# A change to a kernel

A Trainium2 kernel in raw Bass. Each change is traced through the code before it is run; then its result is given, and at the end why.

## The inputs

The reference program's inputs, by name, type and shape:

~~~text
x: float32 [6250, 256]
src: int32 [106250]
dst: int32 [106250]
edge_type_11: int32 [106250]
L0_gnn_weight: float32 [256, 256]
L0_gnn_bias: float32 [256]
L0_gnn_alpha: float32 [11, 1]
L0_mix_Wqkv: float32 [256, 768]
L0_mix_Wout: float32 [256, 256]
L0_mix_gamma: float32 [256]
L0_ffn_sW1: float32 [256, 256]
L0_ffn_sb1: float32 [256]
L0_ffn_sW2: float32 [256, 128]
L0_ffn_sb2: float32 [128]
L0_ffn_sW3: float32 [128, 256]
L0_ffn_sb3: float32 [256]
L0_ffn_eW1: float32 [4, 256, 128]
L0_ffn_eb1: float32 [4, 128]
L0_ffn_eW2: float32 [4, 128, 64]
L0_ffn_eb2: float32 [4, 64]
L0_ffn_eW3: float32 [4, 64, 256]
L0_ffn_eb3: float32 [4, 256]
L0_ffn_gW: float32 [256, 4]
L0_ffn_gb: float32 [4]
~~~

## The kernel

This version passes the check below. Parts that the changes do not touch are left out, as marked.

~~~python
from contextlib import ExitStack
import concourse.bass as bass
from concourse import mybir
F32 = mybir.dt.float32
I32 = mybir.dt.int32
ALU = mybir.AluOpType
ACT = mybir.ActivationFunctionType
AX = mybir.AxisListType
P = 128
EPS = 1e-5
HEADS = 8
COL_SHIFT, ROW_SHIFT, ID_BITS, REL_MASK = 4, 17, 13, 15
ID_MASK = (1 << ID_BITS) - 1
BIAS = 1 << 30
PAD_ROW = 8000
class Tally:
    def __init__(self, eng, sem):
        self.eng, self.sem, self.count, self.marks = eng, sem, 0, 0
    def mark(self, ins):
        ins.then_inc(self.sem, 1)
        self.count = self.count + 1
        self.marks += 1
    def settle(self):
        self.eng.wait_ge(self.sem, self.count)
class FinalUnits:
    def __init__(self, nc, eng, half_rows, unit_rows, units):
        self.nc, self.eng, self.half_rows = nc, eng, half_rows
        self.unit_rows, self.units = unit_rows, units
        self.begun = eng.alloc_register(f"units_begun_{eng.engine.name}")
        eng.reg_mov(self.begun, 0)
    def next(self):
        return self.eng.snap(self.begun, min_val=0, max_val=self.units - 1)
    def left(self):
        return self.eng.If(self.eng.snap(self.begun, min_val=0, max_val=self.units) < self.units)
    def run_left(self, unit):
        steps = 5
        with self.eng.Fori(0, self.units // steps):
            with self.left():
                with self.eng.Fori(0, steps):
                    with self.left():
                        unit(self.next())
    def begin(self):
        self.eng.reg_add(self.begun, self.begun, 1)
    def due(self, i):
        _, rows = self.nc.values_load_multi_w_load_instructions(
            self.half_rows[0:1, bass.ds(i * 2 - 1, 1)], engines=[self.eng.engine], min_val=0,
            max_val=self.unit_rows * self.units - 1,
            skip_runtime_bounds_check_because="clamped to the last node when unpacked, and rows are not negative")
        n = self.eng.snap(self.begun, min_val=0, max_val=self.units)
        return self.eng.If(n * self.unit_rows + (self.unit_rows - 1) < rows[0])
def either(eng, tallies, case, one, other):
    at = [(t.count, t.marks) for t in tallies]
    with eng.If(case):
        one()
    ends = [t.marks for t in tallies]
    for t, (count, marks) in zip(tallies, at):
        t.count, t.marks = count, marks
    with eng.Else():
        other()
    assert ends == [t.marks for t in tallies]
def repeat(eng, tally, body, first, end):
    start = tally.count
    body(first, False)
    per = tally.count - start
    with eng.Fori(first + 1, end) as i:
        if per:
            tally.count = i * per + (start - first * per)
        body(i, True)
    tally.count = start + per * (end - first)
def program(nc, x, src, dst, edge_type, gnn_w, gnn_b, alpha, wqkv, wout, gamma,
            sw1, sb1, sw2, sb2, sw3, sb3, ew1, eb1, ew2, eb2, ew3, eb3, gw, gb, out):
    N, D = x.shape
    E = src.shape[0]
    R = alpha.shape[0]
    K2 = D // P
    U = 125
    UNITS = N // U
    PAIRS = UNITS // 2
    DH = D // HEADS
    SCALE = float(DH) ** -0.5
    NE, EH1, EH2 = ew1.shape[0], ew1.shape[2], ew2.shape[2]
    assert N % (2 * U) == 0 and D == 256 and E % U == 0 and N < PAD_ROW < 1 << ID_BITS
    ECOLS = E // U
    NCOLS = N // U
    MSGS = 2 * E + N
    BITS = (MSGS - 1).bit_length()
    COLS = (1 << BITS) // P
    BLOCKS = COLS // P
    TILES = -(-MSGS // P)
    RING = 16
    HALF = RING // 2
    WINDOW = 64
    PAIR_ACC = 2
    BODIES = -(-TILES // RING)
    HALF_ACC = RING + 1
    BODY_ACC = 2 * HALF_ACC
    TILE_END = BODIES * RING + 1
    WIDE = -(-(N + P) // D) * D
    CHUNK = 10
    CHUNKS = UNITS // CHUNK
    GROUP = CHUNK // 2
    assert UNITS % CHUNK == 0 and UNITS * D <= K2 * WIDE and 4 * PAIRS < BODIES
    GT0 = D + U
    with ExitStack() as ctx:
        def sb(name, shape, dt=F32):
            return ctx.enter_context(nc.sbuf_tensor(name, shape, dt))
        def sem(name):
            return ctx.enter_context(nc.semaphore(name))
        ctx.enter_context(nc.allow_non_contiguous_dma(reason="bias columns of a few hundred elements"))
        xn_dram = nc.dram_tensor("xn_dram", (N, D), F32).ap()
        xnt_dram = nc.dram_tensor("xnt_dram", (P, UNITS, K2 * U), F32).ap()
        xb_dram = nc.dram_tensor("xb_dram", (N, D), F32).ap()
        base_dram = nc.dram_tensor("base_dram", (N, D), F32).ap()
        bank = [ctx.enter_context(nc.psum_tensor(f"bank{i}", [P, 512], F32)) for i in range(8)]
        wqkv_s = sb("wqkv_s", [P, K2, 3 * D])
# ... lines 116 to 123 left out
        gw_s = sb("gw_s", [P, K2, NE])
# ... lines 125 to 131 left out
        gb_b = sb("gb_b", [P, NE])
# ... lines 133 to 139 left out
        before = sb("before", [P, NE, NE])
# ... lines 141 to 148 left out
        xnt = sb("xnt", [P, 2, K2, U])
        t0 = sb("t0", [P, 2, D])
# ... lines 151 to 165 left out
        t3t = sb("t3t", [P, 2, K2, U])
# ... lines 167 to 221 left out
        q_q, q_sub, q_exp, q_norm, q_tr, q_trc, q_o, q_var, q_rstd, q_ln, q_base = (sem(n) for n in (
            "q_q", "q_shifted", "q_exp", "q_softmax", "q_transposed", "q_t", "q_mix", "q_var", "q_rstd",
            "q_layernorm", "q_base"))
# ... lines 225 to 250 left out
        NW = 20
# ... lines 252 to 285 left out
            def rows_of(u):
                return u * U if isinstance(u, int) else sp.snap(u * U)
            t = Tally(sp, s_order["sp"])
            def p1(c, warm):
                at = c * CHUNK if not warm else sp.snap(c * CHUNK)
                at5 = c * CHUNK + GROUP if not warm else sp.snap(c * CHUNK + GROUP)
                for g, a in ((0, at), (1, at5)):
                    sp.wait_ge(n_trc, c * CHUNK + GROUP * (g + 1))
                    sp.dma_start(xnt_dram[:, bass.ds(a, GROUP), :],
                                 xnt_ring[:, GROUP * g:GROUP * g + GROUP].rearrange("p m k n -> p m (k n)")
                                 ).then_inc(n_tstore[g], 16)
                sp.wait_ge(n_xn, c * CHUNK + CHUNK)
                sp.dma_start(xn_dram.rearrange("(u p) d -> p u d", p=U)[:, bass.ds(at, CHUNK), :],
                             x_all[0:U, bass.ds(at, CHUNK), :]).then_inc(n_store, 16)
            repeat(sp, t, p1, 0, CHUNKS)
            def xb(b, warm):
                at = [rows_of(2 * b + s) for s in range(2)]
                for s in range(2):
                    if warm:
                        sp.wait_ge(b_sum, 2 * b + s - 1)
                    sp.dma_start(xin[0:U, s], x[bass.ds(at[s], U), :]).then_inc(b_ld[s], 16)
                for s in range(2):
                    sp.wait_ge(b_sum, 2 * b + s + 1)
                    sp.dma_start(xb_dram[bass.ds(at[s], U), :], t2[0:U, s]).then_inc(b_st[s], 16)
# ... lines 310 to 313 left out
            def load_xnt(b, freed, count):
                at = 2 * b if isinstance(b, int) else sp.snap(2 * b)
                if count is not None:
                    sp.wait_ge(freed, count)
                sp.dma_start(xnt[:].rearrange("p s k n -> p s (k n)"),
                             xnt_dram[:, bass.ds(at, 2), :]).then_inc(s_tl, 16)
            def p2(b, warm):
                load_xnt(b, c_kv, 2 * b if warm else None)
            repeat(sp, t, p2, 0, PAIRS)
            load_xnt(0, c_kv, UNITS)
            def p3(b, warm):
                at = [rows_of(2 * b + s) for s in range(2)]
                if not isinstance(b, int) or b < PAIRS - 1:
                    load_xnt(b + 1, q_q, 2 * b + 2)
                for s in range(2):
                    if warm:
                        sp.wait_ge(q_base, 2 * b)
                    sp.dma_start(xin[0:U, s], xb_dram[bass.ds(at[s], U), :]).then_inc(s_xl[s], 16)
                for s in range(2):
                    sp.wait_ge(q_base, 2 * b + s + 1)
                    sp.dma_start(base_dram[bass.ds(at[s], U), :], t2[0:U, s]).then_inc(s_stored[s], 16)
# ... lines 335 to 340 left out
            def load_base(n):
                at = sp.snap(n * U)
                sp.wait_ge(q_base, n + UNITS)
                sp.dma_start(xin[0:U, 0], base_dram[bass.ds(at, U), :]).then_inc(s_xl[0], 16)
                final.begin()
# ... lines 346 to 352 left out
        def _(pool):
            t = Tally(pool, s_pl)
            t.mark(pool.memset(ident[:], 0.0))
            t.mark(pool.memset(ones[:], 1.0))
            t.mark(pool.memset(half_pow[:], -0.5))
            pool.memset(zeros[:], 0.0).then_inc(s_const, 1)
            t.mark(pool.memset(g5[:], 1.0))
            t.mark(pool.memset(before[:], 1.0))
            t.settle()
            pool.affine_select(out=ident[:], in_=ident[:], compare_op=ALU.not_equal, fill=1.0, base=0,
# ... lines 363 to 374 left out
            def xb(b, warm):
                for s in range(2):
                    if warm:
                        pool.wait_ge(b_st[s], 16 * b)
                    pool.wait_ge(b_ld[s], 16 * b + 16)
                    pool.tensor_tensor(t2[0:U, s], xin[0:U, s], gnnb_b[0:U], ALU.add).then_inc(b_sum, 1)
            repeat(pool, t, xb, 0, PAIRS)
            pool.wait_ge(n_store, 16 * CHUNKS)
# ... lines 383 to 387 left out
            def gathers(i, warm):
                for j in range(RING):
                    if j % HALF == 0:
                        t.settle()
                        pool.wait_ge(g_idx, 2 * i + j // HALF + 1)
                        t.mark(pool.tensor_tensor(carrier[0:1], half_pow[0:1], half_pow[0:1], ALU.add))
                    pool.indirect_dma_start(gath[:, j], None, xn_dram[:, :],
                                            bass.IndirectOffsetOnAxis(ap=cols[:, j:j + 1], axis=0)).then_inc(g_in[j], 16)
            repeat(pool, t, gathers, 0, BODIES)
        @block.scalar
        def _(act):
# ... lines 399 to 401 left out
            def p1(c, warm):
                for m in range(CHUNK + 1):
                    u = c * CHUNK + m
                    if m < CHUNK:
                        act.wait_ge(n_xn, u + 1)
                        if warm or m >= 2:
                            act.wait_ge(n_tr, u - 1)
                        act.copy(t0[0:U, m % 2], x_all[0:U, bass.ds(u, 1), :].rearrange("p a d -> p (a d)")
                                 ).then_inc(n_cp, 1)
                    if m >= 1:
# ... lines 412 to 429 left out
            def p2(b, warm):
                for s in range(2):
                    u = 2 * b + s
                    act.wait_ge(c_kv, u + 1)
                    if warm:
                        act.wait_ge(c_ctx, u - 1)
                    act.activation(t0[0:U, s], bank[4 + s][0:U, 0:D], ACT.Exp).then_inc(c_exp, 1)
                    act.copy(t1[0:U, s], bank[4 + s][0:U, D:2 * D]).then_inc(c_v, 1)
            repeat(act, t, p2, 0, PAIRS)
            def p3(b, warm):
                for s in range(2):
                    u = 2 * b + s
                    act.wait_ge(q_sub, u + 1)
                    if warm:
                        act.wait_ge(q_tr, u - 1)
                    for h in range(HEADS):
                        last = act.activation(t0[0:U, s, h * DH:(h + 1) * DH], bank[4 + s][0:U, h * DH:(h + 1) * DH],
                                              ACT.Exp, bias=head[0:U, s, 2, h:h + 1])
                    last.then_inc(q_exp, 1)
                for s in range(2):
                    u = 2 * b + s
                    act.wait_ge(q_tr, u + 1)
                    if warm:
                        act.wait_ge(q_o, u - 1)
                    act.copy(h1t[:, s], bank[4 + s][:, 0:K2 * U].rearrange("p (k n) -> p k n", k=K2)).then_inc(q_trc, 1)
            repeat(act, t, p3, 0, PAIRS)
            final = FinalUnits(nc, act, half_row, U, UNITS)
            def weights_out(n):
                act.wait_ge(f_gt, n)
                act.copy(g5t[:, 0], bank[5][0:NE + 1, GT0:GT0 + U]).then_inc(f_gtc, 1)
            def result_out(n):
                at = n * U - U if isinstance(n, int) else act.snap(nc.s_assert_within(n * U - U, 0, N - U))
                act.wait_ge(f_res, n)
                act.dma_start(out[bass.ds(at, U), :], t2[0:U, 0]).then_inc(s_stored[0], 16)
            def gate_part(n):
                act.wait_ge(f_zn, n)
                act.copy(t1[0:U, 1], t1[0:U, 0]).then_inc(f_keep, 1)
                act.wait_ge(f_2, n)
                act.activation(h2t[:, 0], bank[5][:, D:D + U], ACT.Relu, bias=sb2_s[:, 0:1]).then_inc(f_h2, 1)
                act.wait_ge(f_gl, n)
                act.activation(gs[0:U, 0, 1], gs[0:U, 0, 0], ACT.Exp).then_inc(f_ge, 1)
                act.wait_ge(f_p, n)
                act.activation(gs[0:U, 0, 4], gs[0:U, 0, 3], ACT.Exp).then_inc(f_pe, 1)
                weights_out(n)
            def unit(acc, n):
                act.wait_ge(g_acc, acc)
                act.copy(xnt[:, 0], agg[:, :, bass.ds(n * U, U)]).then_inc(f_ag, 1)
                with act.If(n > 0):
                    gate_part(n)
                act.wait_ge(f_tr, n + 1)
                act.copy(t3t[:, 0], bank[4][:, D:D + K2 * U].rearrange("p (k n) -> p k n", k=K2)).then_inc(f_znt, 1)
                act.wait_ge(f_h, n + 1)
                for k in range(K2):
# ... lines 483 to 491 left out
            with act.Fori(2 * PAIRS, BODIES) as i:
                with final.due(i):
                    n = final.next()
                    unit(BODY_ACC * i - HALF_ACC, n)
            final.run_left(lambda n: unit(BODY_ACC * BODIES, n))
            gate_part(UNITS)
            result_out(UNITS)
        @block.vector
        def _(dve):
            t = Tally(dve, s_v)
            def do(ins):
                t.mark(ins)
                t.settle()
            V = nc.vector
            dve.wait_ge(s_const, 7)
            dve.wait_ge(s_w, 16 * (NW + 1))
            for b in range(7):
                t.mark(V.tensor_scalar(bit_i[:, b:b + 1], iota_p[:], b, 1, ALU.logical_shift_right, ALU.bitwise_and))
            t.mark(V.memset(kmax[:], -3.0e38))
            t.mark(V.tensor_scalar(spread[:].rearrange("e q p -> e (q p)"),
                                   expert_i[:].rearrange("e q h g -> e (q h g)"), 0.0, None, ALU.is_equal))
            t.settle()
            do(V.tensor_scalar(sign[:], bit_i[:], -2.0, 1.0, ALU.mult, ALU.add))
            V.memset(ctx_t[:], 0.0).then_inc(s_constv, 1)
            dve.wait_ge(s_e, 48)
            A, B = sort_a, sort_b
            Ai, Bi = A[:].bitcast(I32), B[:].bitcast(I32)
            pad = BIAS | PAD_ROW << ROW_SHIFT | R
            t.mark(V.memset(Ai, pad))
            do(V.tensor_scalar(typ_s[0:U], typ_s[0:U], BIAS, None, ALU.bitwise_or))
            for row, col, c0 in ((src_s, dst_s, 0), (dst_s, src_s, ECOLS)):
                do(V.tensor_scalar(mid_s[0:U], col[0:U], COL_SHIFT, None, ALU.logical_shift_left))
                do(V.tensor_tensor(mid_s[0:U], mid_s[0:U], typ_s[0:U], ALU.bitwise_or))
                do(V.tensor_scalar(Ai[0:U, c0:c0 + ECOLS], row[0:U], ROW_SHIFT, None, ALU.logical_shift_left))
                do(V.tensor_tensor(Ai[0:U, c0:c0 + ECOLS], Ai[0:U, c0:c0 + ECOLS], mid_s[0:U], ALU.bitwise_or))
            own = Ai[0:U, 2 * ECOLS:2 * ECOLS + NCOLS]
            do(V.tensor_scalar(own, node_s[0:U], ROW_SHIFT, BIAS | R, ALU.logical_shift_left, ALU.bitwise_or))
            do(V.tensor_scalar(node_s[0:U], node_s[0:U], COL_SHIFT, None, ALU.logical_shift_left))
            do(V.tensor_tensor(own, own, node_s[0:U], ALU.bitwise_or))
            do(V.tensor_scalar(A[:], A[:], sign[:, 0:1], None, ALU.mult))
            buf = [A, B]
            at = 0
            nready = 0
            def compare(j, k, negated=False, ready=False):
                nonlocal at, nready
                todo = []
                def pick(y, x0, x1, op):
                    todo.append((y, x0, x1, op))
                a, o = buf[at], buf[1 - at]
                i = 1 << j
                if k is None:
                    va, vo = (z[:].rearrange("p (o t i) -> p o t i", t=2, i=i) for z in (a, o))
                    pick(vo[:, :, 0], va[:, :, 0], va[:, :, 1], ALU.min)
                    pick(vo[:, :, 1], va[:, :, 0], va[:, :, 1], ALU.max)
                else:
                    m = 1 << (k - j - 1)
                    va, vo = (z[:].rearrange("p (o d m t i) -> p o d m t i", d=2, m=m, t=2, i=i) for z in (a, o))
# ... lines 549 to 567 left out
            def turn():
                nonlocal at, nturn
                signs = turns[nturn][1]
                for q in range(2, 4):
                    dve.wait_ge(s_turn, 4 * nturn + q + 1)
                    for lo, hi, sc in signs[q]:
                        t.mark(V.tensor_scalar(buf[1 - at][:, lo:hi], bank[q][:, lo - 512 * q:hi - 512 * q], sc, None,
                                               ALU.mult))
                t.settle()
                nturn += 1
                dve.wait_ge(s_eva, 2 * nturn)
                at = 1 - at
# ... lines 580 to 596 left out
            do(V.scalar_tensor_tensor(var, var, 1.0 / D, dif, ALU.mult, ALU.add))
            V.tensor_scalar(var, var, EPS, None, ALU.add).then_inc(n_var, 1)
            dve.wait_ge(n_rstd, 1)
            KLAG = 4
            def p1(c, warm):
                for m in range(CHUNK + KLAG):
                    u = c * CHUNK + m
                    if m < CHUNK:
                        xu = x_all[0:U, bass.ds(u, 1)].rearrange("p a d -> p (a d)")
                        V.tensor_scalar(xu, xu, mean_all[0:U, bass.ds(u, 1)], rstd_all[0:U, bass.ds(u, 1)],
                                        ALU.subtract, ALU.mult).then_inc(n_xn, 1)
                    if m >= KLAG:
                        dve.wait_ge(n_kt, u - KLAG + 1)
                        dve.wait_ge(n_kmax, u - KLAG)
                        V.tensor_tensor(kmax[:], bank[3 + (m - KLAG) % 5][:, 0:K2 * U].rearrange("p (k n) -> p k n", k=K2),
                                        kmax[:], ALU.max).then_inc(n_kmax, 1)
            repeat(dve, t, p1, 0, CHUNKS)
            dve.wait_ge(n_kmax, UNITS)
            do(V.tensor_reduce(nkmax[:], kmax[:], AX.X, ALU.max))
            V.tensor_scalar(nkmax[:], nkmax[:], -1.0, None, ALU.mult).then_inc(m_neg, 1)
            for k in range(8, BITS + 1):
                turn()
# ... lines 619 to 625 left out
            S, T = buf[at], buf[1 - at]
# ... lines 627 to 634 left out
            do(V.tensor_tensor(pairs[:, :, 0], pairs[:, :, 0], pairs[:, :, 1], ALU.max))
            do(V.tensor_scalar(wide[:], pairs[:, :, 0], float(WINDOW), None, ALU.is_ge))
            dve.wait_ge(n_zero, 1)
            for s in range(2):
                dve.wait_ge(n_tstore[s], 16 * CHUNKS)
            tmp = gath_flat[:, 0:COLS]
            for r in range(R):
                if r == 0:
                    do(V.tensor_scalar(wgt[:], Ti, 0.0, alpha_b[:, 0:1], ALU.is_equal, ALU.mult))
                else:
                    do(V.tensor_scalar(tmp, Ti, float(r), alpha_b[:, r:r + 1], ALU.is_equal, ALU.mult))
                    do(V.tensor_tensor(wgt[:], wgt[:], tmp, ALU.add))
            def unpack_cols(tile0, j0):
                V.tensor_scalar(cols[:, j0:j0 + HALF], Si[:, bass.ds(tile0, HALF)], COL_SHIFT, ID_MASK,
                                ALU.logical_shift_right, ALU.bitwise_and).then_inc(g_idx, 1)
            unpack_cols(0, 0)
            unpack_cols(HALF, HALF)
            def rows_from(table, at, count):
                _, vals = nc.values_load_multi_w_load_instructions(
                    table[0:1, bass.ds(at, count)], engines=[dve.engine], min_val=0, max_val=N - 1,
                    skip_runtime_bounds_check_because="clamped to the last node when unpacked, and rows are not negative")
                return vals
            def one_hot(i, j, r0, width):
                tile = RING * i + j
                V.tensor_scalar(hot[:, j, 0:width], nodes[:, bass.ds(r0, width)], row_f[:, bass.ds(tile, 1)],
                                wgt[:, bass.ds(tile, 1)], ALU.is_equal, ALU.mult).then_inc(g_hot, 1)
            def add_window(b, r0, width):
                window = agg[:, :, bass.ds(r0, width)]
                return V.tensor_tensor(window, bank[b][:, 0:K2 * width].rearrange("p (k n) -> p k n", k=K2), window,
                                       ALU.add)
            def accumulate_half(i, half, r0):
                dve.wait_ge(g_mm, RING * i + HALF * (half + 1))
                if half or not isinstance(i, int) or i > 0:
                    dve.wait_ge(g_acc, BODY_ACC * i + HALF_ACC * half)
                add_window(half, r0, WINDOW).then_inc(g_acc, HALF_ACC)
            def narrow_body(i, started, beside):
                rows = rows_from(half_row, 2 * i - 1 if started else 2 * i, 3 if started else 2)
                for j in range(RING):
                    if j == PAIR_ACC and started:
                        accumulate_half(i - 1, 1, rows[0])
                        unpack_cols(RING * i + HALF, HALF)
                    if j == HALF + PAIR_ACC:
                        accumulate_half(i, 0, rows[-2])
                        unpack_cols(RING * i + RING, 0)
                    one_hot(i, j, rows[-1] if j >= HALF else rows[-2], WINDOW)
                    if j in beside:
                        beside[j]()
            def wide_body(i, started, beside):
                if started:
                    accumulate_half(i - 1, 1, rows_from(half_row, 2 * i - 1, 1)[0])
                    unpack_cols(RING * i + HALF, HALF)
                for q in range(0, RING, 4):
                    rows = rows_from(first, RING * i + q, 4)
                    for j in range(q, q + 4):
                        one_hot(i, j, rows[j - q], P)
                        dve.wait_ge(g_mm, RING * i + j + 1)
                        if j or started:
                            dve.wait_ge(g_acc, BODY_ACC * i + j)
                        add_window(j % 2, rows[j - q], P).then_inc(g_acc, 1)
                        if j == HALF - 1:
                            unpack_cols(RING * i + RING, 0)
                dve.wait_ge(g_acc, BODY_ACC * i + RING)
                V.memset(bank[1][:, 0:K2 * WINDOW], 0.0).then_inc(g_acc, 1)
                for j in sorted(beside):
                    beside[j]()
            def is_narrow(i):
                _, vals = nc.values_load_multi_w_load_instructions(
                    wide[0:1, bass.ds(i, 1)], engines=[dve.engine], min_val=0, max_val=1,
                    skip_runtime_bounds_check_because="made by a comparison")
                return vals[0] < 1
            def gather_body(i, started, beside, tallies):
                either(dve, tallies, is_narrow(i), lambda: narrow_body(i, started, beside),
                       lambda: wide_body(i, started, beside))
            repeat(dve, t, lambda i, warm: gather_body(i, warm, {}, [t]), 0, PAIRS)
            dve.wait_ge(c_end, K2)
            for h in range(HEADS):
                k, p0 = h // 4, DH * (h % 4)
                t.mark(V.tensor_copy(ctx_t[p0:p0 + DH, k, p0:p0 + DH], bank[6 + k][p0:p0 + DH, h * DH:(h + 1) * DH]))
            for k in range(K2):
                t.mark(V.reciprocal(ksum_r[:, k:k + 1], bank[6 + k][:, D:D + 1]))
            t.settle()
            V.tensor_scalar(ksum_r[:], ksum_r[:], SCALE, None, ALU.mult).then_inc(w_ctx, 1)
            dve.wait_ge(w_ctx, 1)
            dve.wait_ge(w_mm, 1)
            for k in range(K2):
                V.tensor_scalar(mix_w[:, k], bank[4][:, k * D:k * D + D], ksum_r[:, k:k + 1], None,
                                ALU.mult).then_inc(w_done, 1)
            def moments(t, units):
                def do(ins):
                    t.mark(ins)
                    t.settle()
                for q, unit in enumerate(units):
                    t.mark(V.bn_stats(stats[0:U, q], unit))
                t.settle()
                w = len(units)
                st = stats[0:U, 0:w]
                mean, var, dif = mv[0:U, 0:w, 0], mv[0:U, 0:w, 1], mdif[0:U, 0:w]
                t.mark(V.tensor_tensor(mean, st[:, :, 1], st[:, :, 4], ALU.add))
                t.mark(V.tensor_tensor(dif, st[:, :, 1], st[:, :, 4], ALU.subtract))
                do(V.tensor_tensor(var, st[:, :, 2], st[:, :, 5], ALU.add))
                t.mark(V.tensor_scalar(mean, mean, 0.5, None, ALU.mult))
                do(V.scalar_tensor_tensor(dif, dif, 0.25, dif, ALU.mult, ALU.mult))
                do(V.scalar_tensor_tensor(var, var, 1.0 / D, dif, ALU.mult, ALU.add))
                do(V.tensor_scalar(var, var, EPS, None, ALU.add))
                y, a = rstd[0:U, 0:w, 0], newton[0:U, 0:w]
                do(V.tensor_scalar(y.bitcast(I32), var.bitcast(I32), 1, None, ALU.logical_shift_right))
                do(V.tensor_scalar(y.bitcast(I32), y.bitcast(I32), -1.0, float(0x5F3759DF), ALU.mult, ALU.add))
                for _ in range(3):
                    do(V.tensor_tensor(a, y, y, ALU.mult))
                    do(V.scalar_tensor_tensor(a, a, -0.5, var, ALU.mult, ALU.mult))
                    do(V.scalar_tensor_tensor(y, a, 1.5, y, ALU.add, ALU.mult))
            def mix_norm(b):
                for s in range(2):
                    dve.wait_ge(q_o, 2 * b + s + 1)
                moments(t, [bank[6][0:U, 0:D], bank[7][0:U, 0:D]])
                for s in range(2):
                    V.scalar_tensor_tensor(t1[0:U, s], bank[6 + s][0:U, 0:D], mv[0:U, s, 0:1], gamma_b[0:U],
                                           ALU.subtract, ALU.mult).then_inc(q_ln, 1)
                dve.wait_ge(q_ln, 2 * b + 2)
                for s in range(2):
                    dve.wait_ge(s_xl[s], 16 * b + 16)
                    dve.wait_ge(s_stored[s], 16 * b)
                    V.scalar_tensor_tensor(t2[0:U, s], t1[0:U, s], rstd[0:U, s], xin[0:U, s], ALU.mult,
                                           ALU.add).then_inc(q_base, 1)
            def p3_steps(b, warm):
                def heads_max():
                    for s in range(2):
                        q = bank[4 + s][0:U, 0:D].rearrange("p (h d) -> p h d", h=HEADS)
                        dve.wait_ge(q_q, 2 * b + s + 1)
                        t.mark(V.tensor_reduce(head[0:U, s, 0], q, AX.X, ALU.max))
                    t.settle()
                    for s in range(2):
                        V.tensor_scalar(head[0:U, s, 2], head[0:U, s, 0], -1.0, None, ALU.mult).then_inc(q_sub, 1)
                def heads_scale():
                    for s in range(2):
                        e = t0[0:U, s].rearrange("p (h d) -> p h d", h=HEADS)
                        dve.wait_ge(q_exp, 2 * b + s + 1)
                        do(V.tensor_reduce(head[0:U, s, 0], e, AX.X, ALU.add))
                        do(V.reciprocal(head[0:U, s, 1], head[0:U, s, 0]))
                        V.tensor_tensor(e, e, head[0:U, s, 1].unsqueeze(2).to_broadcast([U, HEADS, DH]),
                                        ALU.mult).then_inc(q_norm, 1)
                steps = {9: heads_max, 15: heads_scale}
                if warm:
                    steps[12] = lambda: mix_norm(b - 1)
                return steps
            gather_body(PAIRS, True, p3_steps(0, False), [t])
            repeat(dve, t, lambda i, warm: gather_body(i, True, p3_steps(i - PAIRS, True), [t]), PAIRS + 1, 2 * PAIRS)
            mix_norm(PAIRS - 1)
            final = FinalUnits(nc, dve, half_row, U, UNITS)
            f = Tally(dve, f_order)
            V.memset(carrier[64:65], 0.0).then_inc(f_keep, 1)
            HEAD_STEPS, GATE_STEPS = 19, 12
            fg = Tally(dve, f_gate_order)
            V.memset(carrier[96:97], 0.0).then_inc(f_gate_order, GATE_STEPS)
            def experts(n):
                dve.wait_ge(f_2, n)
                for q in range(NE // 2):
                    last = V.tensor_scalar(e2t[:, 0, q], bank[7][:, q * U:q * U + U], eb2_s[:, q:q + 1], 0.0,
                                           ALU.add, ALU.max)
                last.then_inc(f_e2, 1)
                dve.wait_ge(f_e2, n)
                dve.wait_ge(f_gb, n)
                V.tensor_tensor(e2g[:, 0], e2t[:, 0], bank[3][:, 0:2 * U].rearrange("p (q n) -> p q n", q=2),
                                ALU.mult).then_inc(f_e2g, 1)
            def result(n):
                dve.wait_ge(f_o, n)
                dve.wait_ge(f_keep, n + 1)
                dve.wait_ge(s_stored[0], n * 16 + (16 * PAIRS - 16))
                V.tensor_tensor(t2[0:U, 0], bank[2][0:U, D:2 * D], t1[0:U, 1], ALU.add).then_inc(f_res, 1)
            def residual(n):
                assert f.marks % HEAD_STEPS == 0
                f.count = n * HEAD_STEPS
                dve.wait_ge(f_keep, n + 1)
                dve.wait_ge(f_y, n + 1)
                dve.wait_ge(s_xl[0], n * 16 + (16 * PAIRS + 16))
                V.tensor_tensor(t1[0:U, 0], bank[4][0:U, 0:D], xin[0:U, 0], ALU.add).then_inc(q_base, 1)
                dve.wait_ge(q_base, n + (UNITS + 1))
                moments(f, [t1[0:U, 0]])
                V.tensor_scalar(t0[0:U, 0], t1[0:U, 0], mv[0:U, 0, 0:1], rstd[0:U, 0], ALU.subtract,
                                ALU.mult).then_inc(f_zn, 1)
            def gates(n):
                def do(ins):
                    fg.mark(ins)
                    fg.settle()
                assert fg.marks % GATE_STEPS == 0
                fg.count = n * GATE_STEPS
                g = gs[0:U, 0]
                h = head[0:U, 0, 0]
                dve.wait_ge(f_log, n)
                do(V.tensor_tensor(g[:, 0], bank[2][0:U, 0:NE], gb_b[0:U], ALU.add))
                do(V.tensor_reduce(h[:, 0:1], g[:, 0], AX.X, ALU.max))
                V.tensor_scalar(g[:, 0], g[:, 0], h[:, 0:1], None, ALU.subtract).then_inc(f_gl, 1)
                dve.wait_ge(f_ge, n)
                do(V.tensor_reduce(h[:, 0:1], g[:, 1], AX.X, ALU.add))
                do(V.reciprocal(h[:, 1:2], h[:, 0:1]))
                V.tensor_scalar(g[:, 3], g[:, 1], h[:, 1:2], None, ALU.mult).then_inc(f_p, 1)
                dve.wait_ge(f_p, n)
                mine = g[:, 3].unsqueeze(2).to_broadcast([U, NE, NE])
                other = g[:, 3].unsqueeze(1).to_broadcast([U, NE, NE])
                sq = gsq[0:U, 0]
                fg.mark(V.tensor_tensor(sq[:, 0], other, mine, ALU.is_gt))
                do(V.tensor_tensor(sq[:, 1], other, mine, ALU.is_equal))
                do(V.tensor_tensor(sq[:, 1], sq[:, 1], before[0:U], ALU.mult))
                do(V.tensor_tensor(sq[:, 2], sq[:, 1], sq[:, 0], ALU.add))
                do(V.tensor_reduce(g[:, 5], sq[:, 2], AX.X, ALU.add))
                dve.wait_ge(f_pe, n)
                do(V.scalar_tensor_tensor(g[:, 6], g[:, 5], 1.5, g[:, 4], ALU.is_lt, ALU.mult))
                do(V.tensor_reduce(h[:, 2:3], g[:, 6], AX.X, ALU.add))
                do(V.reciprocal(h[:, 3:4], h[:, 2:3]))
                V.tensor_scalar(g5[0:U, 0, 0:NE], g[:, 6], h[:, 3:4], None, ALU.mult).then_inc(f_g, 1)
            def after_first(n, step):
                def run():
                    with dve.If(n > 0):
                        step(n)
                return run
            def unit_steps(n):
                return {4: after_first(n, gates), 9: lambda: residual(n), 12: after_first(n, experts),
                        15: after_first(n, result)}
            with dve.Fori(2 * PAIRS, BODIES) as i:
                with final.due(i):
                    n = final.next()
                    gather_body(i, True, unit_steps(n), [f, fg])
                    final.begin()
                with dve.Else():
                    gather_body(i, True, {}, [])
            accumulate_half(BODIES - 1, 1, rows_from(half_row, 2 * BODIES - 1, 1)[0])
            def rest(n):
                steps = unit_steps(n)
                for j in sorted(steps):
                    steps[j]()
                final.begin()
            final.run_left(rest)
            gates(UNITS)
            experts(UNITS)
            result(UNITS)
        @block.tensor
        def _(pe):
            M = nc.tensor.matmul
            pe.wait_ge(s_const, 7)
            pe.wait_ge(s_w, 16 * (NW + 1))
            def turn_unit(src_ap, s, to, o, done):
                for k in range(K2):
                    last = pe.transpose(to[:, o + k * U:o + k * U + U], src_ap[:, k * P:(k + 1) * P], ident[0:U, 0:U])
                last.then_inc(done, 1)
            t = Tally(pe, s_order["pe"])
            def p1(c, warm):
                for m in range(CHUNK + 1):
                    u = c * CHUNK + m
                    if m < CHUNK:
                        pe.wait_ge(n_cp, u + 1)
                        if warm or m >= 2:
                            pe.wait_ge(n_trc, u - 1)
                        turn_unit(t0[0:U, m % 2], 0, bank[m % 2], 0, n_tr)
                    if m >= 1:
                        pe.wait_ge(n_trc, u)
                        if warm or m >= 6:
                            pe.wait_ge(n_kmax, u - 5)
                        for f in range(K2):
                            for k in range(K2):
                                last = M(bank[3 + (m - 1) % 5][:, f * U:f * U + U],
                                         wqkv_s[:, k, D + f * P:D + f * P + P], xnt_ring[:, m - 1, k],
                                         start=(k == 0), stop=(k == K2 - 1))
                        last.then_inc(n_kt, 1)
# ... lines 898 to 903 left out
            for n, (to, _) in enumerate(turns):
                pe.wait_ge(s_key, n + 1)
                for q in range(4):
# ... lines 907 to 909 left out
                    last.then_inc(s_turn, 1)
            def narrow_body(i, started, beside):
                for j in range(RING):
                    tile = RING * i + j
                    half = j // HALF
                    if j in beside:
                        beside[j]()
                    pe.wait_ge(g_in[j], 16 * i + 16)
                    pe.wait_ge(g_hot, tile + 1)
                    if j % HALF == 0 and started:
                        pe.wait_ge(g_acc, BODY_ACC * i - HALF_ACC * (1 - half))
                    elif j == 0:
                        pe.wait_ge(s_eva, 2 * len(turns))
                    for k in range(K2):
                        last = M(bank[half][:, k * WINDOW:(k + 1) * WINDOW], gath[:, j, k * P:(k + 1) * P],
                                 hot[:, j, 0:WINDOW], start=(j % HALF == 0 and k == 0), stop=(j % HALF == HALF - 1),
                                 skip_group_check=True)
                    if j % HALF == HALF - 1:
                        last.then_inc(g_mm, HALF)
            def wide_body(i, started, beside):
                for j in range(RING):
                    tile = RING * i + j
                    pe.wait_ge(g_in[j], 16 * i + 16)
                    pe.wait_ge(g_hot, tile + 1)
                    if started or j >= 2:
                        pe.wait_ge(g_acc, BODY_ACC * i + max(j - 1, 0))
                    elif j == 0:
                        pe.wait_ge(s_eva, 2 * len(turns))
                    for k in range(K2):
                        last = M(bank[j % 2][:, k * P:(k + 1) * P], gath[:, j, k * P:(k + 1) * P], hot[:, j],
                                 start=True, stop=True)
                    last.then_inc(g_mm, 1)
                for j in sorted(beside):
                    beside[j]()
            def sums(i, started, beside):
                _, vals = nc.values_load_multi_w_load_instructions(
                    wide[0:1, bass.ds(i, 1)], engines=[pe.engine], min_val=0, max_val=1,
                    skip_runtime_bounds_check_because="made by a comparison")
                either(pe, [], vals[0] < 1, lambda: narrow_body(i, started, beside),
                       lambda: wide_body(i, started, beside))
            def p2_steps(b, warm):
                def kv():
                    pe.wait_ge(s_tl, 16 * b + 16)
                    for s in range(2):
# ... lines 954 to 956 left out
                        for k in range(K2):
                            M(bank[4 + s][0:U, D:2 * D], xnt[:, s, k], wqkv_s[:, k, 2 * D:3 * D], start=(k == 0),
                              stop=(k == K2 - 1))
                        for k in range(K2):
                            M(bank[4 + s][0:U, 0:D], xnt[:, s, k], wqkv_s[:, k, D:2 * D], start=(k == 0), stop=False)
                        M(bank[4 + s][0:U, 0:D], ones[0:1, 0:U], nkrow[:].rearrange("p k n -> p (k n)"), start=False,
                          stop=True).then_inc(c_kv, 1)
                def context():
                    for s in range(2):
                        u = 2 * b + s
                        pe.wait_ge(c_exp, u + 1)
                        pe.wait_ge(c_v, u + 1)
                        for k in range(K2):
                            M(bank[6 + k][:, 0:D], t1[0:U, s, k * P:(k + 1) * P], t0[0:U, s],
                              start=not warm and s == 0, stop=False, skip_group_check=True)
                            last = M(bank[6 + k][:, D:D + 1], t0[0:U, s, k * P:(k + 1) * P], ones[0:U, 0:1],
                                     start=False, stop=False, skip_group_check=True)
                        last.then_inc(c_ctx, 1)
                return {1: kv, 9: context}
            pe.wait_ge(g_idx, 2)
            repeat(pe, t, lambda i, warm: sums(i, warm, p2_steps(i, warm)), 0, PAIRS)
            for k in range(K2):
                M(bank[6 + k][:, 0:D], zeros[:], b5_s[0:1], start=False, stop=True, skip_group_check=True)
                M(bank[6 + k][:, D:D + 1], zeros[:], ones[0:1, 0:1], start=False, stop=True,
                  skip_group_check=True).then_inc(c_end, 1)
            pe.wait_ge(w_ctx, 1)
            pe.wait_ge(s_constv, 1)
            for k in range(K2):
                last = M(bank[4][:, k * D:k * D + D], ctx_t[:, k], wout_s[:, k], start=True, stop=True)
            last.then_inc(w_mm, 1)
            pe.wait_ge(w_done, K2)
            def p3_steps(b, warm):
                def query():
                    pe.wait_ge(s_tl, 16 * (PAIRS + 1) + 16 * b)
                    for s in range(2):
                        if warm:
                            pe.wait_ge(q_trc, 2 * b + s - 1)
                        for k in range(K2):
                            last = M(bank[4 + s][0:U, 0:D], xnt[:, s, k], wqkv_s[:, k, 0:D], start=(k == 0),
                                     stop=(k == K2 - 1))
                        last.then_inc(q_q, 1)
                def turn_query():
                    for s in range(2):
                        pe.wait_ge(q_norm, 2 * b + s - 1)
                        turn_unit(t0[0:U, s], s, bank[4 + s], 0, q_tr)
                def mix():
                    for s in range(2):
                        pe.wait_ge(q_trc, 2 * b + s - 1)
                        for k in range(K2):
                            last = M(bank[6 + s][0:U, 0:D], h1t[:, s, k], mix_w[:, k], start=(k == 0),
                                     stop=(k == K2 - 1))
                        last.then_inc(q_o, 1)
                return {0: turn_query, 3: mix, 6: query} if warm else {6: query}
            repeat(pe, t, lambda i, warm: sums(i, True, p3_steps(i - PAIRS, warm)), PAIRS, 2 * PAIRS)
            last_steps = p3_steps(PAIRS, True)
            last_steps[0]()
            last_steps[3]()
            final = FinalUnits(nc, pe, half_row, U, UNITS)
            def turn_weights(n):
                pe.wait_ge(f_g, n)
                pe.wait_ge(f_h2, n)
                pe.transpose(bank[5][0:NE + 1, GT0:GT0 + U], g5[0:U, 0], ident[0:U, 0:U]).then_inc(f_gt, 1)
            def spread_weights(n):
                pe.wait_ge(f_gtc, n)
                for q in range(NE // 2):
                    last = M(bank[3][:, q * U:q * U + U], spread[:, q], g5t[0:NE, 0], start=True, stop=True)
                last.then_inc(f_gb, 1)
            def mlp_out(n):
                pe.wait_ge(f_e2g, n)
                M(bank[2][0:U, D:2 * D], h2t[:, 0], sw3_s[:], start=True, stop=False)
                M(bank[2][0:U, D:2 * D], g5t[:, 0], b5_s[:], start=False, stop=False)
                for q in range(NE // 2):
                    last = M(bank[2][0:U, D:2 * D], e2g[:, 0, q], ew3_s[:, q], start=False, stop=(q == 1))
                last.then_inc(f_o, 1)
            def graph_out(n):
                pe.wait_ge(f_ag, n + 1)
                for k in range(K2):
                    last = M(bank[4][0:U, 0:D], xnt[:, 0, k], gnnw_s[:, k], start=(k == 0), stop=(k == K2 - 1))
                last.then_inc(f_y, 1)
            def turn_z(n):
                pe.wait_ge(f_zn, n + 1)
                turn_unit(t0[0:U, 0], 0, bank[4], D, f_tr)
            def first_layers(n):
                pe.wait_ge(f_znt, n + 1)
                for k in range(K2):
                    last = M(bank[2][0:U, 0:NE], t3t[:, 0, k], gw_s[:, k], start=(k == 0), stop=(k == K2 - 1))
                last.then_inc(f_log, 1)
                for p in range(K2):
                    for k in range(K2):
                        M(bank[5][:, p * U:p * U + U], sw1_s[:, k, p * P:p * P + P], t3t[:, 0, k],
                          start=(k == 0), stop=(k == K2 - 1))
                for e in range(NE):
                    for k in range(K2):
                        last = M(bank[6][:, e * U:e * U + U], ew1_s[:, k, e], t3t[:, 0, k], start=(k == 0),
                                 stop=(k == K2 - 1))
                last.then_inc(f_h, 1)
            def second_layers(n):
                pe.wait_ge(f_relu, n)
                for k in range(K2):
                    M(bank[5][:, D:D + U], sw2_s[:, k], h1t[:, 0, k], start=(k == 0), stop=(k == K2 - 1))
                for e in range(NE):
                    p0 = EH2 * (e % 2)
                    last = M(bank[7][p0:p0 + EH2, (e // 2) * U:(e // 2) * U + U], ew2_s[:, e], e1t[:, 0, e],
                             start=True, stop=True)
                last.then_inc(f_2, 1)
            def after_first(n, step):
                def run():
                    with pe.If(n > 0):
                        step(n)
                return run
            def unit_steps(n):
                return {0: after_first(n, second_layers), 1: lambda: graph_out(n), 5: after_first(n, turn_weights),
                        7: after_first(n, spread_weights), 10: lambda: turn_z(n), 13: lambda: first_layers(n),
                        15: after_first(n, mlp_out)}
            with pe.Fori(2 * PAIRS, BODIES) as i:
                with final.due(i):
                    n = final.next()
                    sums(i, True, unit_steps(n))
                    final.begin()
                with pe.Else():
                    sums(i, True, {})
            def rest(n):
                steps = unit_steps(n)
                for j in sorted(steps):
                    steps[j]()
                final.begin()
            final.run_left(rest)
            second_layers(UNITS)
            turn_weights(UNITS)
            spread_weights(UNITS)
            mlp_out(UNITS)
_INS = ["x", "src", "dst", "edge_type_11", "L0_gnn_weight", "L0_gnn_bias", "L0_gnn_alpha", "L0_mix_Wqkv",
        "L0_mix_Wout", "L0_mix_gamma", "L0_ffn_sW1", "L0_ffn_sb1", "L0_ffn_sW2", "L0_ffn_sb2", "L0_ffn_sW3",
        "L0_ffn_sb3", "L0_ffn_eW1", "L0_ffn_eb1", "L0_ffn_eW2", "L0_ffn_eb2", "L0_ffn_eW3", "L0_ffn_eb3",
        "L0_ffn_gW", "L0_ffn_gb"]
def kernel(**inputs):
# ... lines 1093 to 1098 left out
    for name in _INS:
        a = _np.ascontiguousarray(inputs[name])
        arrays[f"in_{name}_dram"] = a
        args.append(nc.dram_tensor(f"in_{name}_dram", a.shape, _mybir.dt.from_np(a.dtype), kind="ExternalInput").ap())
    shape = inputs["x"].shape
    args.append(nc.dram_tensor("out_0_dram", shape, _mybir.dt.float32, kind="ExternalOutput").ap())
    program(nc, *args)
    r = _run(nc, [arrays], core_ids=[0])
    return r.results[0]["out_0_dram"]
~~~

## The check

Each version is built for the chip and then run in the instruction-level simulator with its race detector on. The run must end, and the outputs must be finite and agree with the reference within bounds. A version can fail by a data race, a semaphore race, a deadlock, NaN or inf, wrong values, a read of memory that it has not written, or a refusal by the build. The simulator fills memory that was never written with NaN and refuses most reads of bytes that still belong to an earlier tile.

## Change 1, to the kernel above

~~~diff
--- before.py
+++ after.py
@@ -443,7 +443,7 @@
                     if warm:
                         act.wait_ge(q_tr, u - 1)
                     for h in range(HEADS):
-                        last = act.activation(t0[0:U, s, h * DH:(h + 1) * DH], bank[4 + s][0:U, h * DH:(h + 1) * DH],
+                        last = act.activation(t0[0:U, s, h * DH:(h + 1) * DH], bank[2 + s][0:U, h * DH:(h + 1) * DH],
                                               ACT.Exp, bias=head[0:U, s, 2, h:h + 1])
                     last.then_inc(q_exp, 1)
                 for s in range(2):
@@ -733,9 +733,9 @@
                 t.mark(V.tensor_tensor(dif, st[:, :, 1], st[:, :, 4], ALU.subtract))
                 do(V.tensor_tensor(var, st[:, :, 2], st[:, :, 5], ALU.add))
                 t.mark(V.tensor_scalar(mean, mean, 0.5, None, ALU.mult))
+                t.mark(V.tensor_scalar(var, var, 1.0 / D, EPS, ALU.mult, ALU.add))
                 do(V.scalar_tensor_tensor(dif, dif, 0.25, dif, ALU.mult, ALU.mult))
-                do(V.scalar_tensor_tensor(var, var, 1.0 / D, dif, ALU.mult, ALU.add))
-                do(V.tensor_scalar(var, var, EPS, None, ALU.add))
+                do(V.tensor_tensor(var, var, dif, ALU.add))
                 y, a = rstd[0:U, 0:w, 0], newton[0:U, 0:w]
                 do(V.tensor_scalar(y.bitcast(I32), var.bitcast(I32), 1, None, ALU.logical_shift_right))
                 do(V.tensor_scalar(y.bitcast(I32), y.bitcast(I32), -1.0, float(0x5F3759DF), ALU.mult, ALU.add))
@@ -759,7 +759,7 @@
             def p3_steps(b, warm):
                 def heads_max():
                     for s in range(2):
-                        q = bank[4 + s][0:U, 0:D].rearrange("p (h d) -> p h d", h=HEADS)
+                        q = bank[2 + s][0:U, 0:D].rearrange("p (h d) -> p h d", h=HEADS)
                         dve.wait_ge(q_q, 2 * b + s + 1)
                         t.mark(V.tensor_reduce(head[0:U, s, 0], q, AX.X, ALU.max))
                     t.settle()
@@ -773,9 +773,9 @@
                         do(V.reciprocal(head[0:U, s, 1], head[0:U, s, 0]))
                         V.tensor_tensor(e, e, head[0:U, s, 1].unsqueeze(2).to_broadcast([U, HEADS, DH]),
                                         ALU.mult).then_inc(q_norm, 1)
-                steps = {9: heads_max, 15: heads_scale}
+                steps = {5: heads_max, 13: heads_scale}
                 if warm:
-                    steps[12] = lambda: mix_norm(b - 1)
+                    steps[9] = lambda: mix_norm(b - 1)
                 return steps
             gather_body(PAIRS, True, p3_steps(0, False), [t])
             repeat(dve, t, lambda i, warm: gather_body(i, True, p3_steps(i - PAIRS, True), [t]), PAIRS + 1, 2 * PAIRS)
@@ -848,7 +848,7 @@
                         step(n)
                 return run
             def unit_steps(n):
-                return {4: after_first(n, gates), 9: lambda: residual(n), 12: after_first(n, experts),
+                return {4: after_first(n, gates), 9: lambda: residual(n), 10: after_first(n, experts),
                         15: after_first(n, result)}
             with dve.Fori(2 * PAIRS, BODIES) as i:
                 with final.due(i):
@@ -926,6 +926,8 @@
                                  skip_group_check=True)
                     if j % HALF == HALF - 1:
                         last.then_inc(g_mm, HALF)
+                if RING in beside:
+                    beside[RING]()
             def wide_body(i, started, beside):
                 for j in range(RING):
                     tile = RING * i + j
@@ -990,9 +992,9 @@
                     pe.wait_ge(s_tl, 16 * (PAIRS + 1) + 16 * b)
                     for s in range(2):
                         if warm:
-                            pe.wait_ge(q_trc, 2 * b + s - 1)
+                            pe.wait_ge(q_exp, 2 * b + s - 1)
                         for k in range(K2):
-                            last = M(bank[4 + s][0:U, 0:D], xnt[:, s, k], wqkv_s[:, k, 0:D], start=(k == 0),
+                            last = M(bank[2 + s][0:U, 0:D], xnt[:, s, k], wqkv_s[:, k, 0:D], start=(k == 0),
                                      stop=(k == K2 - 1))
                         last.then_inc(q_q, 1)
                 def turn_query():
@@ -1006,11 +1008,11 @@
                             last = M(bank[6 + s][0:U, 0:D], h1t[:, s, k], mix_w[:, k], start=(k == 0),
                                      stop=(k == K2 - 1))
                         last.then_inc(q_o, 1)
-                return {0: turn_query, 3: mix, 6: query} if warm else {6: query}
+                return {0: query, 2: turn_query, 5: mix} if warm else {0: query}
             repeat(pe, t, lambda i, warm: sums(i, True, p3_steps(i - PAIRS, warm)), PAIRS, 2 * PAIRS)
             last_steps = p3_steps(PAIRS, True)
-            last_steps[0]()
-            last_steps[3]()
+            last_steps[2]()
+            last_steps[5]()
             final = FinalUnits(nc, pe, half_row, U, UNITS)
             def turn_weights(n):
                 pe.wait_ge(f_g, n)
@@ -1066,8 +1068,8 @@
                 return run
             def unit_steps(n):
                 return {0: after_first(n, second_layers), 1: lambda: graph_out(n), 5: after_first(n, turn_weights),
-                        7: after_first(n, spread_weights), 10: lambda: turn_z(n), 13: lambda: first_layers(n),
-                        15: after_first(n, mlp_out)}
+                        7: after_first(n, spread_weights), 10: lambda: turn_z(n), 13: after_first(n, mlp_out),
+                        RING: lambda: first_layers(n)}
             with pe.Fori(2 * PAIRS, BODIES) as i:
                 with final.due(i):
                     n = final.next()
~~~

### Trace

**Step 1. Hunks in order.**
1. ACT `p3`: the Exp reads `bank[2 + s]`, not `bank[4 + s]`.
2. DVE `moments`: `1/D` and `EPS` fused; touches `var`, `dif`, tallies `t`, `f`, `HEAD_STEPS`.
3. DVE `heads_max` reads `bank[2 + s]`.
4. DVE p3 slots: 9→5, 15→13, `mix_norm` 12→9.
5. DVE final: `experts` 12→10.
6. PE `narrow_body`: calls `beside[RING]` after the loop.
7. PE `query`: waits `q_exp` instead of `q_trc`, writes `bank[2 + s]`.
8. PE p3 slots: query 0, turn_query 2, mix 5; `last_steps` renumbered.
9. PE final: `mlp_out` at 13, `first_layers` at 16, so their order swaps.

**Step 2. Hunk 2, arithmetic and ordering.** Old: var = var/D + 0.25·dif² + EPS. New: (var/D + EPS) + 0.25·dif². The same value up to rounding. The new `t.mark` on `var` follows a `do` that settled `var`. The following `do(dif...)` settles everything before `var + dif`. Same-engine order is closed.

**Step 3. Hunk 2, the mark count against `HEAD_STEPS = 19`.** Old marks with one unit: bn_stats 1; mean, dif, var 3 (total 4); mean·0.5 (5); dif² (6); var (7); EPS (8); two seed ops (10); 3×3 Newton (19). This matches 19.
New: 1, then 3 (4), mean·0.5 (5), fused var (6), dif² (7), add (8), seeds (10), Newton (19). One op added, two replaced by one: still 19. `assert f.marks % HEAD_STEPS == 0` and `f.count = n * HEAD_STEPS` remain true.

**Step 4. Hunk 6 and `either`.** `wide_body` runs `sorted(beside)`, which includes key 16 last. `narrow_body` now runs it after tile 15. `rest` also uses `sorted`. `first_layers` runs once per unit on every path. p2 and p3 dictionaries hold no key 16.

**Step 5. Steady state of banks 2/3 in p3.** Does query(b) overwrite what ACT or DVE still reads? It waits `q_exp >= 2b+s-1`. At b=1, s=0 that is 1, the Exp of unit 0. That Exp waited `q_sub >= 1`, which follows the settled reduces of both banks. At b=1, s=1 it is 2. Both readers are done.
ACT Exp and DVE reduce on one bank: `q_sub` is incremented after `t.settle()`, so they do not overlap.
First write, b=0: the latest readers of banks 2/3 before it are `turn()` on DVE. PE has since waited on `g_hot`, produced after DVE's settled turns. Users in left-out lines are not guessed at.

**Step 6. Bank 4+s after the `q_trc` wait moved.** turn_query in body b writes `bank[4+s]` for pair b-1. The earlier reader is the ACT copy of pair b-2. mix in body b-1 waited `q_trc >= 2(b-1)+s-1`; at b=2 that is 1 and 2, the copies of pair 0. Those waits precede turn_query on the PE queue. At b=1 the prior reader of `bank[4]` is the `mix_w` scaling, covered by `pe.wait_ge(w_done, K2)`; that of `bank[5]` is ACT's copy in `p2`, covered by the `c_v` wait in `context`. No overlap here.

**Step 7. Banks 6+s: mix against mix_norm.** `mix` waits only on `q_trc`. mix in body b writes pair b-1 into `bank[6+s]`. The previous content, pair b-2, is read by `mix_norm(b-2)` in DVE body b-1, slot 9.
- The chain: mix(body b) waits `q_trc` for pair b-1; ACT waited `q_tr`; turn_query waited `q_norm >= 2b+s-1`, from `heads_scale` at slot 13 of DVE body b-1.
- Before that, DVE passed `dve.wait_ge(q_ln, 2 * b + 2)` inside mix_norm at slot 9, which covers the last bank reads.

Ordered, in the wide path too, since sorted order is 5, 9, 13.
`t0`: ACT Exp of pair b waits `q_tr >= u-1`, the transpose of pair b-1. Does it deadlock? PE order in body b is query(0), turn_query(2). turn_query needs only `q_norm` from the previous body, so it proceeds.

**Step 8. Cross-engine cycles in p3.** DVE slot 5 needs `q_q`; PE slot 0 needs only `s_tl` and `q_exp` of the previous pair. SP's `load_xnt(b+1, q_q, 2b+2)` follows query(b), and the stores before it need `q_base` of pair b-1 in SP's order: p3(b) loads xnt b+1 first, then waits `q_base >= 2b`, then `2b+s+1`. So `load_xnt(b+1)` is issued only after p3(b-1) ends, needing mix_norm(b-1).

For b=0: load xnt 1 after `q_q >= 2`; p3(0) then waits `q_base` 1, 2 from mix_norm(0) at DVE body 1 slot 9. query(1) needs xnt 1, already issued.
For query(2): load issued in p3(1), after mix_norm(0) in DVE body 1. PE body 2 comes later. mix_norm(0) needs mix at PE body 1 slot 5, which needs `g_hot` up to tile 4; DVE slot 5 needs query(1) at slot 0. ACT: Exp(0), copies(0) after turn_query at body 1 slot 2, then Exp(1). No cycle appears.

**Step 9. Final phase, bank 2: mlp_out then first_layers.** mlp_out(n) writes `bank[2][0:U, D:2*D]` and increments `f_o`. DVE `result(n)` waits `f_o >= n` and reads `bank[2][0:U, D:2*D]`. first_layers(n) now follows on PE and writes `bank[2][0:U, 0:NE]`, waiting only `f_znt >= n+1`.
- `f_znt` comes from the ACT copy after `f_tr`, from turn_z at slot 10, after `f_zn` from `residual` at DVE slot 9. That chain lies before `result` at DVE slot 15.
- PE's tile waits reach `g_hot >= tile 15 + 1`; DVE issues `one_hot` for j=15 before `beside[15]`. Again before `result`.
- `f_res` is waited only by ACT `result_out`, not by PE.

So at n=1 the PE write to columns 0:4 and the DVE read of columns 256:512 of bank 2, partitions 0–124, are both released after mlp_out with nothing between them. Old order: first_layers preceded mlp_out, and `f_o` on the last matmul covered it. The Trainium skill, "PSUM — Partial Sum Buffer", states that a TensorE write and a VectorE read in the same bank and quadrant collide even at disjoint columns. No printed line orders this pair, in the narrow, wide or `rest` path.

**Step 10. Remaining final places.** Part of ACT `unit` (lines 483–491, with `f_relu` and likely `result_out`) is left out. mlp_out(13) needs `f_e2g` from experts at DVE slot 10, which needs `f_gb` from PE slot 7; reachable. `bank[5]` in first_layers versus the `g5t` copy: spread_weights waited `f_gtc`. `gates(n+1)` reading bank 2 waits `f_log`, which follows mlp_out on PE. `second_layers(n+1)` at slot 0 needs `f_relu`, available after slot 16 without DVE help. Transition into bank 2/3 from p3: the last Exp precedes the last `q_trc` copy on ACT, through the `q_norm`/`q_tr` chain.

**Step 11. Weighing.** Counts, values and p3 ordering close. The one open finding is step 9: an unordered PE write and DVE read in bank 2, arising at every unit n ≥ 1. The bytes are disjoint, so the outcome depends on the detector treating the bank as the unit; the check lists bank conflicts as races. The forecast is a PSUM bank conflict reported as a data race, with a pass as the main alternative.

Verdict before the run: it fails with a data race (chance of passing: 27 in 100).

### Result

The version failed with a data race.

~~~text
PsumBankConflict: PSUM bank conflict (core 0): DVE READ(bank2) and the earlier PE WRITE(bank2) both use PSUM bank 2, partitions 0-31, and nothing orders them: the earlier instruction is PE instruction #3127 and engine DVE is only synchronized with PE instructions through #3119.
Prior Instruction I-8532 :  PE Matmult out=[dt.float32@bank2_set:[[512, 125], [1, 4]]] in=[dt.float32@gw_s_set+4:[[8, 128], [1, 4]], dt.float32@t3t_set+125:[[500, 128], [1, 125]]] start_tensor_calc=False stop_tensor_calc=True tile_size=(128, 128) tile_position=(0, 0)  update:S[f_logits]++1
Current Instruction I-5276 : DVE TensorTensor wait:S[stored0]>=R[DVE_tmp_5273] out=[dt.float32@t2_set:[[512, 125], [1, 256]]] in=[dt.float32@bank2_set+256:[[512, 125], [1, 256]], dt.float32@t1_set+256:[[512, 125], [1, 256]]] op=AluOpType.add  update:S[f_result]++1
~~~

## Trying a fix

Step 9 found this. PE #3127, updating `f_logits`, is the gate matmul of `first_layers`; DVE is the `result` add, updating `f_result`. DVE knows PE only through #3119. The swapped slots need the wait on `f_res` that PE lacks; inside `first_layers` it covers narrow, wide and `rest` paths.

~~~diff
--- before.py
+++ after.py
@@ -1040,4 +1040,5 @@
                 turn_unit(t0[0:U, 0], 0, bank[4], D, f_tr)
             def first_layers(n):
+                pe.wait_ge(f_res, n)
                 pe.wait_ge(f_znt, n + 1)
                 for k in range(K2):
~~~

`f_res >= n` puts the bank 2 read of `result(n)` before the gate matmul; at n = 0 it is already met. No printed cycle appears: `result(n)` needs `mlp_out(n)`, `gate_part(n)` and the previous store, none of which needs `first_layers(n)`. Later `f_res` increments follow PE's next `f_o`. The left-out ACT lines around `result_out`, and a fault after unit 1 that this one hid, are the remaining risks. Chance of passing: 88 in 100.

The patched version passed the check.

The pass confirms that `pe.wait_ge(f_res, n)` in `first_layers` cures the fault on the simulated path; the patched version was not run on a chip. The wait gives up the overlap of `result(n)` with all of `first_layers(n)`, the matmuls into banks 5 and 6 included. The slot swap stays. The run tested all hunks together and none alone, and it does not show which of the narrow, wide and `rest` paths it took.

## Why change 1 failed

The deciding rule is in the message and in the Trainium skill, "PSUM — Partial Sum Buffer": a TensorE write and a VectorE read that nothing orders must be kept apart by bank and quadrant, whatever the columns. In the original kernel `first_layers(n)` stood before `mlp_out(n)` on PE, so `dve.wait_ge(f_o, n)` in `result` covered both writes to bank 2; that page states that matmuls complete in program order.

By the same page a chip would be harmed if the two overlap: error status 1004 and, in most cases, wrong data for the reader (not run).

The trace in hindsight. Step 9 decided it: it named the write, the read, both column ranges and the lost cover of `f_o`. The 19 marks of step 3 recount to 19 before and after. The message settles the doubt of step 11: the detector takes bank and quadrant as the unit, disjoint bytes included. Step 11's remark that the check lists bank conflicts goes too far, since the list does not name them.

Step 9's "`f_res` is waited only by ACT `result_out`" holds for the printed lines of the failing version. Steps 5 and 10 touched on left-out lines, and step 10 guessed at `result_out`; the patched version, whose only repair is a wait, shows no fault there in the simulator.

To carry over. When two PE steps that write the same PSUM bank swap order, list every other engine's access to that bank in the same quadrants. For each PE write there, check that the access still waits on a semaphore raised by that write or by a later PE matmul, or that PE waits for the access before it writes, as the patch does. Disjoint columns in one bank and quadrant give no protection.
